# A change to a kernel

A Trainium2 kernel in Tile for eight cores. Each change is traced through the code before it is run; then its result is given, and at the end why.

## The inputs

From the reference program:

~~~python
kernel_name = 'mk_adj_seq_d2_adj_r2_b2ab8b'
~~~

The reference program's inputs, by name, type and shape, before any split over the cores:

~~~text
x: bfloat16 [16, 512, 256]
adj: bfloat16 [16, 512, 512]
L0_gnn_Wq: bfloat16 [256, 256]
L0_gnn_bq: bfloat16 [256]
L0_gnn_Wk: bfloat16 [256, 256]
L0_gnn_bk: bfloat16 [256]
L0_gnn_Wc: bfloat16 [256, 256]
L0_gnn_gamma: bfloat16 [256]
L0_gnn_beta: bfloat16 [256]
L1_gnn_Wq: bfloat16 [256, 256]
L1_gnn_bq: bfloat16 [256]
L1_gnn_Wk: bfloat16 [256, 256]
L1_gnn_bk: bfloat16 [256]
L1_gnn_Wv: bfloat16 [256, 256]
L1_gnn_bv: bfloat16 [256]
L1_gnn_Wo: bfloat16 [256, 256]
L1_gnn_bo: bfloat16 [256]
L1_gnn_gamma: bfloat16 [256]
L1_gnn_beta: bfloat16 [256]
~~~

## The kernel

This version passes the check below.

~~~python
import concourse.bass as bass
import concourse.tile as tile
from concourse import mybir
from concourse.libnrt import (
    TRN2_NUM_CORES_PER_NODE,
    PhysicalAddress,
    get_dma_mask_from_physical,
    logical_to_physical_core_id,
)
BF = mybir.dt.bfloat16
F32 = mybir.dt.float32
ACT = mybir.ActivationFunctionType
ALU = mybir.AluOpType
CORES = ("core_a", "core_b", "hbm")
NB = 2
P = 128
N = 512
D = 256
H = 8
DK = 32
T = N // P
DT = D // P
QH = 2
ORDER = {'qk00': 73.0, 'deg0': 9.1, 'S0': 112.9, 'm00': 135.4, 'm10': -52.7, 'e00': 38.8, 'P0': -9.7, 'sum0': -46.0, 'cx0': 6.9, 'z0': -8.7, 'yT0': 54.5, 'qk10': 69.5, 'v0': 136.5, 'lg0': -45.5, 'ex0': 142.0, 'wt0': 43.7, 'pv0': 126.8, 'o0': -45.9, 'oT0': -36.9, 'wo0': -7.9, 'var0': -21.7, 'fin0': -21.4, 'qk01': -5.9, 'deg1': 121.3, 'S1': 110.5, 'm01': 16.3, 'm11': 111.6, 'e01': 159.0, 'P1': 127.1, 'sum1': 55.4, 'cx1': 82.8, 'z1': 69.2, 'yT1': -2.3, 'qk11': -27.5, 'v1': -34.7, 'lg1': 142.3, 'ex1': -9.4, 'wt1': 59.6, 'pv1': 51.3, 'o1': -11.5, 'oT1': -36.3, 'wo1': -8.2, 'var1': 140.2, 'fin1': -1.9, 'woa0': 149.9, 'woa1': 143.9, 'woC': 140.5, 'cb': 129.9}
MASKS = ['VGVGVGGGVVVVVVVV', 'GVVVGVVVGVVGVVVV']
def input_shard_spec():
    return {"x": (CORES, None, None), "adj": (CORES, None, None)}
class Op:
    def __init__(self, eng, cost, fn, r=(), w=(), alloc=(), prio=0.0, avail=0.0):
        self.engs = eng
        self.costs = dict(zip(eng, cost if isinstance(cost, tuple) else (cost,)))
        self.fn, self.r, self.w = fn, list(r), list(w)
        self.alloc, self.prio, self.avail = list(alloc), prio, avail
        self.eng = self.start = self.end = None
class Plan:
    LAT = 150.0
    def __init__(self, slots):
        self.slots = dict(slots)
        self.ops = []
    def add(self, *a, **k):
        op = Op(*a, **k)
        op.idx = len(self.ops)
        self.ops.append(op)
        return op
    def solve(self):
        writers, users = {}, {}
        for op in self.ops:
            for k in op.r:
                assert k in writers, k
            op.deps = {o.idx for k in op.r + op.w for o in writers.get(k, [])}
            for k in op.w:
                writers.setdefault(k, []).append(op)
            for k in set(op.r + op.w):
                users.setdefault(k, []).append(op)
        busy = {}
        live = {}
        free = {t: [0.0] * n for t, n in self.slots.items()}
        todo = list(self.ops)
        order = []
        while todo:
            ready = []
            for op in todo:
                t, ok = op.avail, True
                for d in op.deps:
                    o = self.ops[d]
                    if o.end is None:
                        ok = False
                        break
                    t = max(t, o.end + self.LAT)
                if not ok:
                    continue
                need = {}
                for _, tag in op.alloc:
                    need[tag] = need.get(tag, 0) + 1
                for tag, n in need.items():
                    if len(free[tag]) < n:
                        ok = False
                        break
                    t = max(t, sorted(free[tag])[n - 1])
                if ok:
                    ready.append((t, op))
            assert ready, [o.w for o in todo[:10]]
            load = {}
            cands = {}
            for t, op in sorted(ready, key=lambda p: (p[1].prio, p[1].idx)):
                best = None
                for e in op.engs:
                    s = max(t, busy.get(e, 0.0))
                    q = max(s, busy.get(e, 0.0) + load.get(e, 0.0)) + op.costs[e]
                    if best is None or q < best[0]:
                        best = (q, e, s)
                q, e, s = best
                load[e] = load.get(e, 0.0) + op.costs[e]
                cands.setdefault(e, []).append((s, op))
            pick = None
            for e, lst in cands.items():
                now = min(s for s, _ in lst)
                op = min((o for s, o in lst if s <= now + 1e-6), key=lambda o: (o.prio, o.idx))
                if pick is None or now < pick[0]:
                    pick = (now, e, op)
            now, e, op = pick
            op.eng, op.start, op.end = e, now, now + op.costs[e]
            busy[e] = op.end
            for key, tag in op.alloc:
                free[tag].remove(min(free[tag]))
                live[key] = tag
            todo.remove(op)
            order.append(op)
            for k in set(op.r + op.w):
                if k in live and all(u.end is not None for u in users[k]):
                    free[live.pop(k)].append(max(u.end for u in users[k]) + self.LAT)
        order.sort(key=lambda o: (o.start, o.idx))
        return order
def kernel(tc, ins, outs):
    nc = tc.nc
    out = outs[0]
    from contextlib import ExitStack
    with ExitStack() as es:
        const = es.enter_context(tc.sbuf_pool(name="const", bufs=1))
        epool = es.enter_context(tc.sbuf_pool(name="epool", bufs=6))
        wpool = es.enter_context(tc.sbuf_pool(name="wpool", bufs=20))
        small = es.enter_context(tc.sbuf_pool(name="small", bufs=4))
        ps_l = es.enter_context(tc.psum_pool(name="ps_l", bufs=3))
        ps_m = es.enter_context(tc.psum_pool(name="ps_m", bufs=2))
        pools = {"lg": ps_l, "mm": ps_m}
        warm = const.tile([P, N], BF, name="warm")
        nc.vector.memset(warm[:], 0.0)
        xT_sb = [const.tile([P, DT, N], BF, name=f"xT{b}") for b in range(NB)]
        aT_sb = [const.tile([P, T, N], BF, name=f"aT{b}") for b in range(NB)]
        x_sb = [const.tile([P, T, D], BF, name=f"x{b}") for b in range(NB)]
        w = {}
        for nm in ("L0_gnn_Wq", "L0_gnn_Wk", "L0_gnn_Wc", "L1_gnn_Wo"):
            w[nm] = const.tile([P, DT, D], BF, name=nm)
        wT = {}
        for nm in ("L1_gnn_Wq", "L1_gnn_Wk", "L1_gnn_Wv"):
            wT[nm] = const.tile([P, DT, D], BF, name=nm + "T")
        def ldx(eng, b):
            eng.dma_start(out=x_sb[b][:], in_=ins["x"][b].rearrange("(t p) d -> p t d", p=P))
        def ldw(eng, nm):
            eng.dma_start(out=w[nm][:], in_=ins[nm].rearrange("(t p) d -> p t d", p=P))
        def ldT(dst, src):
            nc.sync.dma_start_transpose(out=dst[:], in_=src)
        colnames = ["L0_gnn_bq", "L0_gnn_gamma", "L0_gnn_beta", "L1_gnn_bq", "L1_gnn_bv", "L1_gnn_bo"]
        cols = const.tile([P, len(colnames), DT], BF, name="cols")
        def ldc(eng, i):
            with nc.allow_non_contiguous_dma(reason="small bias column"):
                eng.dma_start(out=cols[:, i, :], in_=ins[colnames[i]].rearrange("(t p) -> p t", p=P))
        gb = const.tile([P, 2, D], BF, name="gb")
        cbz = const.tile([P, 2, D], BF, name="cbz")
        e0m = const.tile([P, P], BF, name="e0m")
        ldT(xT_sb[0], ins["x"][0])
        ldw(nc.scalar, "L0_gnn_Wq")
        ldw(nc.scalar, "L0_gnn_Wk")
        ldc(nc.gpsimd, 0)
        ldT(aT_sb[0], ins["adj"][0])
        ldw(nc.scalar, "L0_gnn_Wc")
        ldx(nc.scalar, 0)
        ldT(xT_sb[1], ins["x"][1])
        for nm in ("L1_gnn_Wq", "L1_gnn_Wk", "L1_gnn_Wv"):
            ldT(wT[nm], ins[nm][:, :])
        ldT(aT_sb[1], ins["adj"][1])
        for i in (1, 2, 3, 4, 5):
            ldc(nc.gpsimd, i)
        ldx(nc.sync, 1)
        ldw(nc.sync, "L1_gnn_Wo")
        ident = const.tile([P, P], BF, name="ident")
        nc.gpsimd.memset(ident[:], 0.0)
        nc.gpsimd.affine_select(
            out=ident[:], in_=ident[:], pattern=[[-1, P]], compare_op=ALU.not_equal,
            fill=1.0, base=0, channel_multiplier=1,
        )
        cen = const.tile([P, DT, D], BF, name="cen")
        nc.gpsimd.memset(cen[:], -1.0 / D)
        nc.gpsimd.affine_select(
            out=cen[:], in_=cen[:], pattern=[[P, DT], [-1, D]], compare_op=ALU.not_equal,
            fill=1.0 - 1.0 / D, base=0, channel_multiplier=1,
        )
        for i, nm in enumerate(("L1_gnn_gamma", "L1_gnn_beta")):
            nc.gpsimd.dma_start(out=gb[:, i, :], in_=ins[nm].rearrange("(o d) -> o d", o=1).to_broadcast([P, D]))
        colf = const.tile([P, len(colnames), DT], F32, name="colf")
        bvr = const.tile([P, 2, DT, P], BF, name="bvr")
        v_ext = [const.tile([P, T, H, DK + 1], BF, name=f"v{b}") for b in range(NB)]
        p_sb = [const.tile([P, T, D], BF, name=f"p{b}") for b in range(NB)]
        mhalf = const.tile([P, 2], F32, name="mhalf")
        ones = const.tile([P, 1], BF, name="ones")
        scr = const.tile([P, 1], F32, name="scr")
        nc.vector.memset(scr[:], 0.0)
        nc.scalar.activation(scr[:], scr[:], ACT.Exp)
        nc.vector.memset(mhalf[:], -0.5)
        nc.vector.memset(ones[:], 1.0)
        nc.vector.memset(e0m[:], 0.0)
        nc.vector.memset(e0m[0:1, :], 1.0)
        nc.vector.memset(cbz[:], 0.0)
        for b in range(NB):
            nc.vector.memset(v_ext[b][:, :, :, DK : DK + 1], 1.0)
        woC = const.tile([P, DT, D], BF, name="woC")
        plan = Plan({"lg": 3, "mm": 2})
        PS = {}
        C = 0.52
        def add(eng, cost, fn, r=(), w=(), alloc=(), prio=0.0, avail=0.0):
            if eng[0] == "Q":
                eng = (eng,)
            def emit(e):
                for key, tag, shape, dt in alloc:
                    PS[key] = pools[tag].tile(shape, dt, name="ps_" + tag, tag=tag)
                if len(eng) > 1:
                    fn(e)
                else:
                    fn()
            plan.add(eng, cost, emit, r=r, w=w, alloc=[(a[0], a[1]) for a in alloc], prio=prio, avail=avail)
        def copy(eng, dst, src):
            if eng == "A":
                nc.scalar.copy(dst, src)
            elif eng == "V":
                nc.vector.tensor_copy(dst, src)
        def affine(eng, dst, src, scale, bias):
            if eng == "A":
                nc.scalar.activation(dst, src, ACT.Identity, bias=bias, scale=1.0 if scale is None else scale)
            elif scale is None:
                nc.vector.tensor_scalar(dst, src, bias, None, ALU.add)
            else:
                nc.vector.tensor_scalar(dst, src, scale, bias, ALU.mult, ALU.add)
        for key, t in (("xT0", 3250), ("L0_gnn_Wq", 3700), ("L0_gnn_Wk", 4100), ("bq", 3400), ("aT0", 6050), ("L0_gnn_Wc", 6500),
                       ("x0", 7000), ("xT1", 7500), ("L1_gnn_WqT", 8500), ("L1_gnn_WkT", 9600), ("L1_gnn_WvT", 10800), ("aT1", 13000),
                       ("x1", 14000), ("L1_gnn_Wo", 14500), ("cols", 8500), ("gb", 17500), ("ident", 11000), ("cen", 13000)):
            add("L", 0.0, lambda: None, w=[key], avail=t)
        def warmup():
            for _ in range(7):
                nc.tensor.matmul(PS["warm"][:], lhsT=warm[:, 0:P], rhs=warm[:], start=True, stop=True)
        add("T", 3500, warmup, w=["warm"], alloc=[("warm", "mm", [P, N], F32)], prio=-10)
        add("V", 100, lambda: nc.vector.tensor_copy(colf[:, 0:1, :], cols[:, 0:1, :]), r=["bq"], w=["bqf"], prio=0)
        add("G", 150, lambda: nc.gpsimd.tensor_copy(colf[:, 1:, :], cols[:, 1:, :]), r=["cols"], w=["colf"], prio=0)
        add("G", 560, lambda: nc.gpsimd.tensor_copy(bvr[:], cols[:, 4:6, :].unsqueeze(3).to_broadcast([P, 2, DT, P])),
            r=["cols"], w=["bvr"], prio=30)
        def wo_prep():
            for di in range(DT):
                for do in range(DT):
                    nc.tensor.matmul(PS["woC"][:, di, :], lhsT=w["L1_gnn_Wo"][:, do, di * P : (di + 1) * P], rhs=cen[:, do, :],
                                     start=(do == 0), stop=(do == DT - 1))
        add("T", 1024 * C, wo_prep, r=["L1_gnn_Wo", "cen"], w=["woCp"], alloc=[("woC", "mm", [P, DT, D], F32)], prio=ORDER["woC"])
        plan.ops[-1].w.append("woC")
        add("AV", (478, 598), lambda e: copy(e, woC[:], PS["woC"][:]), r=["woC"], w=["woCs"], prio=ORDER["woC"])
        def prep_c():
            k = 0
            for t in range(DT):
                for lh, rh in ((bvr[:, 0, t, :], woC[:, t, :]), (bvr[:, 1, t, :], cen[:, t, :])):
                    nc.tensor.matmul(PS["cb"][:], lhsT=lh, rhs=rh, start=(k == 0), stop=(k == 2 * DT - 1))
                    k += 1
        add("T", 1024 * C, prep_c, r=["bvr", "woCs"], w=["cb"], alloc=[("cb", "mm", [P, D], F32)], prio=ORDER["cb"])
        add("AV", (480, 600), lambda e: copy(e, cbz[0:1], PS["cb"][0:1, :].unsqueeze(1).to_broadcast([1, 2, D])), r=["cb"], w=["cbz"], prio=ORDER["cb"])
        rc0 = const.tile([P, NB, T], F32, name="rc0")
        rc1 = const.tile([P, NB, QH, 2, 2, 4], F32, name="rc1")
        box = []
        def groups(b, qh):
            return [[0], [1]] if (b, qh) == (NB - 1, QH - 1) else [[0, 1]]
        chunks = [(b, qh, ts) for b in range(NB) for qh in range(QH) for ts in groups(b, qh)]
        every = [const.tile([P, 8, len(ts), D], BF, name=f"every{i}") for i, (_, _, ts) in enumerate(chunks)]
        ov = out.rearrange("(r b) (t p) d -> b p r t d", b=NB, p=P)
        node_ids = range(TRN2_NUM_CORES_PER_NODE)
        phys = [[logical_to_physical_core_id(lg, parity, trn_type="TRN2") for lg in node_ids] for parity in range(2)]
        arms = TRN2_NUM_CORES_PER_NODE * (1 if phys[0] == phys[1] else 2)
        def gather(b, qh, ts, fin):
            k = chunks.index((b, qh, ts))
            cc = box[0]
            sem, dst = cc.sems[k], every[k]
            t0 = 2 * qh + ts[0]
            for arm in tc.SwitchCoreId([mybir.EngineType.Pool, mybir.EngineType.SP], n=arms):
                table = phys[arm.node_id_4 & 1]
                rank = arm.logical % 8
                root = arm.logical - rank
                if rank:
                    pa = PhysicalAddress.from_phys(table[root])
                    cc.remote_dma(dst[:, rank], fin[:], remote_sem=sem, pid=pa.pnc, routing_id=pa.rid,
                                  dma_engine_mask=get_dma_mask_from_physical(table[arm.logical], table[root]))
                else:
                    if k == 0:
                        cc.wait_entry_barrier(synchronizes=[])
                    total = sum(get_dma_mask_from_physical(table[root + r], table[root]).bit_count() for r in range(1, 8))
                    nc.sync.dma_start(out=ov[b][:, 0, t0 : t0 + len(ts)], in_=fin[:])
                    cc.wait_inc(sem, total, acquire=[dst[:]])
                    for i in range(len(ts)):
                        nc.sync.dma_start(out=ov[b][:, 1:8, t0 + i], in_=dst[:, 1:8, i, :])
        def build(b, masks, S):
            x, xT, aT = x_sb[b], xT_sb[b], aT_sb[b]
            s = str(b)
            def tile_(shape, name, dt=BF):
                return const.tile(shape, dt, name=name + s)
            qT0, kT0 = tile_([P, DT, N], "qT0"), tile_([P, DT, N], "kT0")
            m0, m1 = tile_([P, T, N], "m0"), tile_([P, T, N], "m1")
            e0 = tile_([P, T, N], "e0")
            s0, z = tile_([P, T, D], "s0"), tile_([P, T, D], "z")
            yT = tile_([P, DT, N], "yT")
            qT, kT = tile_([P, DT, N], "qT1"), tile_([P, DT, N], "kT1")
            o, oT = tile_([P, T, D], "o"), tile_([P, DT, N], "oT")
            mv0, rs0 = tile_([P, T, 2], "mv0", F32), tile_([P, T], "rstd0", F32)
            mv1, rs1 = tile_([P, T, 2], "mv1", F32), tile_([P, T], "rstd1", F32)
            for do in range(DT):
                for dst, nm, i in ((qT0, "L0_gnn_Wq", 0), (kT0, "L0_gnn_Wk", 1)):
                    key = f"pj0{s}{do}{i}"
                    def pe(do=do, nm=nm, key=key):
                        for di in range(DT):
                            nc.tensor.matmul(PS[key][:], lhsT=w[nm][:, di, do * P : (do + 1) * P], rhs=xT[:, di, :],
                                             start=(di == 0), stop=(di == DT - 1))
                    add("T", 1024 * C, pe, r=["xT" + s, nm], w=[key], alloc=[(key, "mm", [P, N], F32)], prio=S["qk0"])
                    if i == 0:
                        add("AV", (571, 658),
                            lambda e, dst=dst, do=do, key=key: affine(e, dst[:, do, :], PS[key][:], None, colf[:, 0, do : do + 1]),
                            r=[key, "bqf"], w=["qk0" + s], prio=S["qk0"])
                    else:
                        add("AV", (478, 598), lambda e, dst=dst, do=do, key=key: copy(e, dst[:, do, :], PS[key][:]),
                            r=[key], w=["qk0" + s], prio=S["qk0"])
            for kp in range(2):
                sl = slice(2 * kp, 2 * kp + 2)
                add("V", 350, lambda sl=sl: nc.vector.tensor_scalar(m0[:, sl, :], aT[:, sl, :], 0.0, None, ALU.not_equal),
                    r=["aT" + s], w=[f"m0{s}{kp}"], prio=S["m0"])
                add("VG", (350, 1010), lambda e, sl=sl: (nc.vector if e == "V" else nc.gpsimd).tensor_scalar(
                    m1[:, sl, :], aT[:, sl, :], 3e38, 1e-8, ALU.min, ALU.max),
                    r=["aT" + s], w=[f"m1{s}{kp}"], prio=S["m1"])
            for kp in range(2):
                key = f"S{s}{kp}"
                def pe(kp=kp, key=key):
                    for i in range(2):
                        kt = kp * 2 + i
                        for di in range(DT):
                            nc.tensor.matmul(PS[key][:, i, :], lhsT=kT0[:, di, kt * P : (kt + 1) * P], rhs=qT0[:, di, :],
                                             start=(di == 0), stop=(di == DT - 1))
                add("T", 2048 * C, pe, r=["qk0" + s], w=[key], alloc=[(key, "lg", [P, 2, N], F32)], prio=S["S"])
                er = f"er0{s}{kp}"
                def ex(key=key, er=er):
                    PS[er] = epool.tile([P, 2, N], BF, name="er")
                    nc.scalar.activation(PS[er][:], PS[key][:], ACT.Exp, scale=1.0 / 16.0)
                add("A", 904, ex, r=[key], w=[er], prio=S["S"])
                sl = slice(2 * kp, 2 * kp + 2)
                add("V", 602, lambda sl=sl, er=er: nc.vector.tensor_mul(e0[:, sl, :], PS[er][:], m0[:, sl, :]),
                    r=[er, f"m0{s}{kp}"], w=["e0" + s], prio=S["e0"])
            for t2 in range(2):
                key = f"P{s}{t2}"
                def pe(t2=t2, key=key):
                    for i in range(2):
                        t = t2 * 2 + i
                        for di in range(DT):
                            nc.tensor.matmul(PS[key][:, i, :], lhsT=xT[:, di, t * P : (t + 1) * P], rhs=w["L0_gnn_Wc"][:, di, :],
                                             start=(di == 0), stop=(di == DT - 1))
                add("T", 1024 * C, pe, r=["xT" + s, "L0_gnn_Wc"], w=[key], alloc=[(key, "mm", [P, 2, D], F32)], prio=S["P"])
                add("AV", (478, 598), lambda e, t2=t2, key=key: copy(e, p_sb[b][:, 2 * t2 : 2 * t2 + 2, :], PS[key][:]),
                    r=[key], w=["P" + s], prio=S["P"])
            dz = tile_([P, T], "dz", F32)
            rc = rc0[:, b, :]
            def count(src, key):
                for t in range(T):
                    for kt in range(T):
                        nc.tensor.matmul(PS[key][:, t : t + 1], lhsT=src[:, kt, t * P : (t + 1) * P], rhs=ones[:],
                                         start=(kt == 0), stop=(kt == T - 1))
            dk, sk = "deg" + s, "sum" + s
            add("T", 16 * 28, lambda: count(m0, dk), r=[f"m0{s}0", f"m0{s}1"], w=[dk], alloc=[(dk, "mm", [P, T], F32)], prio=S["deg"])
            add("V", 75, lambda: nc.vector.tensor_scalar(dz[:], PS[dk][:], 0.0, None, ALU.is_equal), r=[dk], w=["dz" + s], prio=S["m0"])
            add("T", 16 * 28, lambda: count(e0, sk), r=["e0" + s], w=[sk], alloc=[(sk, "mm", [P, T], F32)], prio=S["sum"])
            def recip():
                nc.vector.tensor_add(rc, PS[sk][:], dz[:])
                nc.vector.reciprocal(rc, rc)
            add("V", 270, recip, r=[sk, "dz" + s], w=["rc" + s], prio=S["sum"])
            for u in range(2):
                key = f"cx{s}{u}"
                def pe(u=u, key=key):
                    for i in range(2):
                        t = 2 * u + i
                        for kt in range(T):
                            nc.tensor.matmul(PS[key][:, i, :], lhsT=e0[:, kt, t * P : (t + 1) * P], rhs=p_sb[b][:, kt, :],
                                             start=(kt == 0), stop=(kt == T - 1))
                add("T", 2048 * C, pe, r=["e0" + s, "P" + s], w=[key], alloc=[(key, "mm", [P, 2, D], F32)], prio=S["cx"])
                def post(u=u, key=key):
                    for i in range(2):
                        t = 2 * u + i
                        nc.vector.scalar_tensor_tensor(s0[:, t, :], PS[key][:, i, :], rc[:, t : t + 1], x[:, t, :], ALU.mult, ALU.add)
                    st = [small.tile([P, 6], F32, name="st") for _ in range(2)]
                    for i in range(2):
                        nc.vector.bn_stats(st[i][:], s0[:, 2 * u + i, :])
                    for i in range(2):
                        nc.vector.bn_aggr(mv0[:, 2 * u + i, :], st[i][:])
                add("V", 1740, post, r=[key, "rc" + s, "x" + s], w=[f"s0{s}{u}"], prio=S["cx"])
                def rst(sl=slice(2 * u, 2 * u + 2)):
                    nc.gpsimd.tensor_scalar(rs0[:, sl], mv0[:, sl, 1], 1.0, 1e-5, ALU.mult, ALU.add)
                    nc.gpsimd.tensor_tensor(rs0[:, sl], rs0[:, sl], mhalf[:], ALU.pow)
                add("G", 950, rst, r=[f"s0{s}{u}"], w=[f"rs0{s}{u}"], prio=-1)
                def zz(e, u=u):
                    ts = slice(2 * u, 2 * u + 2)
                    if e == "G":
                        nm = small.tile([P, 2], F32, name="nm")
                        nc.gpsimd.tensor_scalar(nm[:], mv0[:, ts, 0], -1.0, 0.0, ALU.mult, ALU.add)
                        nc.gpsimd.tensor_tensor(nm[:], nm[:], rs0[:, ts], ALU.mult)
                    for i in range(2):
                        t = 2 * u + i
                        if e == "G":
                            nc.gpsimd.tensor_scalar(z[:, t, :], s0[:, t, :], rs0[:, t : t + 1], nm[:, i : i + 1], ALU.mult, ALU.add)
                        else:
                            nc.vector.tensor_scalar(z[:, t, :], s0[:, t, :], mv0[:, t, 0:1], rs0[:, t : t + 1], ALU.subtract, ALU.mult)
                add("VG", (520, 1650), zz, r=[f"rs0{s}{u}"], w=[f"z{s}{u}"], prio=S["z"])
            for dt in range(DT):
                key = f"zTp{s}{dt}"
                def pe(dt=dt, key=key):
                    for t in range(T):
                        nc.tensor.transpose(PS[key][:, t, :], z[:, t, dt * P : (dt + 1) * P], ident[:])
                add("T", 4 * 128 * C, pe, r=[f"z{s}0", f"z{s}1", "ident"], w=[key], alloc=[(key, "mm", [P, T, P], BF)], prio=S["yT"])
                add("AV", (664, 420),
                    lambda e, dt=dt, key=key: affine(e, yT[:, dt, :], PS[key][:].rearrange("p a b -> p (a b)"),
                                                     colf[:, 1, dt : dt + 1], colf[:, 2, dt : dt + 1]),
                    r=[key, "colf"], w=["yT" + s], prio=S["yT"])
            for do in range(DT):
                for dst, nm, i in ((qT, "L1_gnn_Wq", 0), (kT, "L1_gnn_Wk", 1)):
                    key = f"pj1{s}{do}{i}"
                    def pe(do=do, nm=nm, key=key):
                        for di in range(DT):
                            nc.tensor.matmul(PS[key][:], lhsT=wT[nm][:, di, do * P : (do + 1) * P], rhs=yT[:, di, :],
                                             start=(di == 0), stop=(di == DT - 1))
                    add("T", 1024 * C, pe, r=["yT" + s, nm + "T"], w=[key], alloc=[(key, "mm", [P, N], F32)], prio=S["qk1"] + do)
                    if i == 0:
                        add("AV", (571, 658),
                            lambda e, dst=dst, do=do, key=key: affine(e, dst[:, do, :], PS[key][:], None, colf[:, 3, do : do + 1]),
                            r=[key, "colf"], w=[f"qk1{s}{do}"], prio=S["qk1"] + do)
                    else:
                        add("AV", (478, 598), lambda e, dst=dst, do=do, key=key: copy(e, dst[:, do, :], PS[key][:]),
                            r=[key], w=[f"qk1{s}{do}"], prio=S["qk1"] + do)
            for t2 in range(2):
                key = f"vp{s}{t2}"
                def pe(t2=t2, key=key):
                    for i in range(2):
                        t = t2 * 2 + i
                        for di in range(DT):
                            nc.tensor.matmul(PS[key][:, i, :], lhsT=yT[:, di, t * P : (t + 1) * P], rhs=wT["L1_gnn_Wv"][:, di, :],
                                             start=(di == 0), stop=(di == DT - 1))
                add("T", 1024 * C, pe, r=["yT" + s, "L1_gnn_WvT"], w=[key], alloc=[(key, "mm", [P, 2, D], F32)], prio=S["v"])
                add("AV", (490, 620), lambda e, t2=t2, key=key: copy(e, v_ext[b][:, 2 * t2 : 2 * t2 + 2, :, 0:DK],
                                                                   PS[key][:].rearrange("p t (h d) -> p t h d", h=H)),
                    r=[key], w=["v" + s], prio=S["v"])
            n = 0
            for qh in range(QH):
                for g in range(2):
                    p2 = (qh * 2 + g) * 4
                    for kp in range(2):
                        ks = [f"lg{s}{qh}{g}{kp}{i}" for i in range(2)]
                        def pe(qh=qh, g=g, kp=kp, ks=ks):
                            for i in range(2):
                                kt = 2 * kp + i
                                for j in range(4):
                                    r = j * DK
                                    nc.tensor.matmul(PS[ks[j // 2]][:, j % 2, i * D : (i + 1) * D],
                                                     lhsT=kT[r : r + DK, g, kt * P : (kt + 1) * P],
                                                     rhs=qT[r : r + DK, g, qh * D : (qh + 1) * D], start=True, stop=True)
                        add("T", 520, pe, r=[f"qk1{s}{g}"], w=ks, alloc=[(k, "lg", [P, 2, N], F32) for k in ks],
                            prio=S["lg"] + p2 + kp)
                        for i in range(2):
                            k = ks[i]
                            def ex(k=k):
                                PS["er" + k] = epool.tile([P, 2, N], BF, name="er")
                                nc.scalar.activation(PS["er" + k][:], PS[k][:], ACT.Exp, scale=float(DK) ** -0.5)
                            add("A", 904, ex, r=[k], w=["er" + k], prio=S["ex"] + p2 + kp)
                            def mask(e, k=k, kp=kp, qh=qh):
                                PS["wt" + k] = wpool.tile([P, 2, 2, D], BF, name="wt")
                                m = m1[:, 2 * kp : 2 * kp + 2, qh * D : (qh + 1) * D].unsqueeze(1).to_broadcast([P, 2, 2, D])
                                eng = nc.vector if e == "V" else nc.gpsimd
                                eng.tensor_mul(PS["wt" + k][:], PS["er" + k][:].rearrange("p h (k q) -> p h k q", k=2), m)
                            which = masks[n % len(masks)]
                            n += 1
                            add(which, {"V": (602,), "G": (2300,), "VG": (602, 2300)}[which],
                                mask if len(which) > 1 else (lambda mask=mask, which=which: mask(which)),
                                r=["er" + k, f"m1{s}{kp}"], w=[f"wt{s}{qh}{g}"], prio=S["wt"] + p2 + kp)
                    for ti, ts in enumerate(groups(b, qh)):
                        nt = len(ts)
                        key = f"pv{s}{qh}{g}{ti}"
                        def pv(qh=qh, g=g, key=key, ts=ts):
                            for i, t in enumerate(ts):
                                for j in range(4):
                                    for kt in range(T):
                                        wt = PS[f"wtlg{s}{qh}{g}{kt//2}{j//2}"]
                                        nc.tensor.matmul(PS[key][:, i, j, :], lhsT=wt[:, j % 2, kt % 2, t * P : (t + 1) * P],
                                                         rhs=v_ext[b][:, kt, g * 4 + j, :], start=(kt == 0), stop=(kt == T - 1))
                        add("T", nt * 16 * 28, pv, r=[f"wt{s}{qh}{g}", "v" + s], w=[key],
                            alloc=[(key, "mm", [P, nt, 4, DK + 1], F32)], prio=S["pv"] + p2)
                        def nrm(qh=qh, g=g, key=key, ts=ts):
                            rc = rc1[:, b, qh, g, ts[0] : ts[-1] + 1]
                            nc.vector.reciprocal(rc, PS[key][:, :, :, DK])
                            nc.vector.tensor_mul(
                                o[:, 2 * qh + ts[0] : 2 * qh + ts[-1] + 1, g * P : (g + 1) * P].rearrange("p t (h d) -> p t h d", h=4),
                                PS[key][:, :, :, 0:DK], rc.unsqueeze(3).to_broadcast([P, len(ts), 4, DK]))
                        add("V", 310 + 135 * nt, nrm, r=[key], w=[f"o{s}{qh}{g}{ti}"], prio=S["o"] + p2)
                        tk = f"oTp{s}{qh}{g}{ti}"
                        def tr(qh=qh, g=g, tk=tk, ts=ts):
                            for i, t in enumerate(ts):
                                nc.tensor.transpose(PS[tk][:, i, :], o[:, 2 * qh + t, g * P : (g + 1) * P], ident[:])
                        add("T", nt * 128 * C, tr, r=[f"o{s}{qh}{g}{ti}"], w=[tk], alloc=[(tk, "mm", [P, nt, P], BF)], prio=S["oT"] + p2)
                        add("AV", (60 + 104 * nt, 65 + 70 * nt), lambda e, qh=qh, g=g, tk=tk, ts=ts: copy(
                            e, oT[:, g, qh * D + ts[0] * P : qh * D + (ts[-1] + 1) * P], PS[tk][:].rearrange("p a b -> p (a b)")),
                            r=[tk], w=[f"oT{s}{qh}{g}{ti}"], prio=S["oT"] + p2)
                for ti, ts in enumerate(groups(b, qh)):
                    nt = len(ts)
                    wk = f"wo{s}{qh}{ti}"
                    ab = slice(2 * qh + ts[0], 2 * qh + ts[-1] + 1)
                    def wo(half, qh=qh, wk=wk, ts=ts):
                        if half == 0:
                            nc.tensor.matmul(PS[wk][:].rearrange("p a b -> p (a b)"), lhsT=e0m[:],
                                             rhs=cbz[:, 0 : len(ts), :].rearrange("p a b -> p (a b)"), start=True, stop=False)
                        for i, t in enumerate(ts):
                            q = slice((2 * qh + t) * P, (2 * qh + t + 1) * P)
                            if half == 0:
                                for di in range(DT):
                                    nc.tensor.matmul(PS[wk][:, i, :], lhsT=yT[:, di, q], rhs=cen[:, di, :], start=False, stop=False)
                            nc.tensor.matmul(PS[wk][:, i, :], lhsT=oT[:, half, q], rhs=woC[:, half, :], start=False,
                                             stop=(half == 1 and i == len(ts) - 1))
                    add("T", nt * 4 * 256 * C, lambda wo=wo: wo(0), r=[f"oT{s}{qh}0{ti}", "woCs", "cbz", "yT" + s], w=[wk],
                        alloc=[(wk, "mm" if nt == 2 else "lg", [P, nt, D], F32)], prio=S["woa"] + p2)
                    add("T", nt * 256 * C, lambda wo=wo: wo(1), r=[f"oT{s}{qh}1{ti}"], w=[wk], prio=S["wo"] + p2)
                    for i, t in enumerate(ts):
                        def var(e, t=2 * qh + t, i=i, wk=wk):
                            if e == "A":
                                junk = small.tile([P, D], BF, name="junk")
                                nc.scalar.activation(junk[:], PS[wk][:, i, :], ACT.Square, scale=1.0 / 16.0, accum_out=mv1[:, t, 1:2])
                            else:
                                st = small.tile([P, 6], F32, name="st")
                                nc.vector.bn_stats(st[:], PS[wk][:, i, :])
                                nc.vector.bn_aggr(mv1[:, t, :], st[:])
                        add("AV", (360, 540), var, r=[wk], w=[f"mv1{s}{qh}{ti}"], prio=S["var"] + p2)
                    def rst1(sl=ab, nt=nt):
                        nc.gpsimd.tensor_scalar(rs1[:, sl], mv1[:, sl, 1], 1.0, 1e-5, ALU.mult, ALU.add)
                        nc.gpsimd.tensor_tensor(rs1[:, sl], rs1[:, sl], mhalf[:, 0:nt], ALU.pow)
                    add("G", 600 + 170 * nt, rst1, r=[f"mv1{s}{qh}{ti}"], w=[f"rs1{s}{qh}{ti}"], prio=-1)
                    t1 = tile_([P, 2, D], f"t1{qh}{ti}_")
                    def sc1(qh=qh, wk=wk, t1=t1, ts=ts):
                        for i, t in enumerate(ts):
                            t = 2 * qh + t
                            nc.vector.scalar_tensor_tensor(t1[:, i, :], PS[wk][:, i, :], rs1[:, t : t + 1], gb[:, 0, :], ALU.mult, ALU.mult)
                    add("V", 396 * nt, sc1, r=[wk, f"rs1{s}{qh}{ti}", "gb"], w=[f"t1{s}{qh}{ti}"], prio=S["fin"] + p2)
                    fin = tile_([P, nt, D], f"fin{qh}{ti}_")
                    def sc2(e, t1=t1, fin=fin, nt=nt):
                        (nc.vector if e == "V" else nc.gpsimd).tensor_add(fin[:], t1[:, 0:nt, :], gb[:, 1:2, :].to_broadcast([P, nt, D]))
                    add("VG", (65 + 135 * nt, 60 + 510 * nt), sc2, r=[f"t1{s}{qh}{ti}"], w=[f"fin{s}{qh}{ti}"], prio=S["fin"] + p2)
                    add("G", 350, lambda qh=qh, ts=ts, fin=fin: gather(b, qh, ts, fin), r=[f"fin{s}{qh}{ti}"], w=[f"out{s}{qh}{ti}"], prio=-2)
                    add("R", 500 + 1030 * nt, lambda: None, r=[f"out{s}{qh}{ti}"], w=[f"arr{s}{qh}{ti}"], prio=0)
                    add(f"Q{s}{qh}{ti}", 1000, lambda: None, r=[f"arr{s}{qh}{ti}"], w=[f"iss{s}{qh}{ti}"], prio=0)
                    add("D", 1460 * nt, lambda: None, r=[f"iss{s}{qh}{ti}"], w=[f"dma{s}{qh}{ti}"], prio=0)
        for b in range(NB):
            build(b, MASKS[b], {k[:-1]: v for k, v in ORDER.items() if k[-1] == str(b)})
        order = plan.solve()
        with tc.collective(replica_groups=[list(range(8))], shared_outs=[e[:] for e in every], sems=len(chunks)) as cc:
            box.append(cc)
            with tc.manual_schedule():
                for op in order:
                    op.fn(op.eng)
~~~

## The check

Each version is built for the chip and then run in the instruction-level simulator with its race detector on. The run must end, and the outputs must be finite and agree with the reference within bounds. A version can fail by a data race, a semaphore race, a deadlock, NaN or inf, wrong values, a read of memory that it has not written, or a refusal by the build. The simulator fills memory that was never written with NaN and refuses most reads of bytes that still belong to an earlier tile. Tile gives a tile its slot at its first write; tiles of one tag take their slots in the order in which the code first writes them, while other ready work may be reordered; a deadlock over slots is found when the kernel is built.

## Change 1, to the kernel above

~~~diff
--- before.py
+++ after.py
@@ -123,6 +123,7 @@
         ps_l = es.enter_context(tc.psum_pool(name="ps_l", bufs=3))
         ps_m = es.enter_context(tc.psum_pool(name="ps_m", bufs=2))
         pools = {"lg": ps_l, "mm": ps_m}
+        es.enter_context(tc.manual_schedule())
         warm = const.tile([P, N], BF, name="warm")
         nc.vector.memset(warm[:], 0.0)
         xT_sb = [const.tile([P, DT, N], BF, name=f"xT{b}") for b in range(NB)]
@@ -183,6 +184,8 @@
         p_sb = [const.tile([P, T, D], BF, name=f"p{b}") for b in range(NB)]
         mhalf = const.tile([P, 2], F32, name="mhalf")
         ones = const.tile([P, 1], BF, name="ones")
+        floor = const.tile([P, 1, 1], F32, name="floor")
+        nc.vector.memset(floor[:], 1e-8)
         scr = const.tile([P, 1], F32, name="scr")
         nc.vector.memset(scr[:], 0.0)
         nc.scalar.activation(scr[:], scr[:], ACT.Exp)
@@ -195,6 +198,10 @@
             nc.vector.memset(v_ext[b][:, :, :, DK : DK + 1], 1.0)
         woC = const.tile([P, DT, D], BF, name="woC")
         plan = Plan({"lg": 3, "mm": 2})
+        closing = ExitStack()
+        def join():
+            box.append(closing.enter_context(tc.collective(
+                replica_groups=[list(range(8))], shared_outs=[e[:] for e in every], sems=len(chunks))))
         PS = {}
         C = 0.52
         def add(eng, cost, fn, r=(), w=(), alloc=(), prio=0.0, avail=0.0):
@@ -222,12 +229,13 @@
                 nc.vector.tensor_scalar(dst, src, scale, bias, ALU.mult, ALU.add)
         for key, t in (("xT0", 3250), ("L0_gnn_Wq", 3700), ("L0_gnn_Wk", 4100), ("bq", 3400), ("aT0", 6050), ("L0_gnn_Wc", 6500),
                        ("x0", 7000), ("xT1", 7500), ("L1_gnn_WqT", 8500), ("L1_gnn_WkT", 9600), ("L1_gnn_WvT", 10800), ("aT1", 13000),
-                       ("x1", 14000), ("L1_gnn_Wo", 14500), ("cols", 8500), ("gb", 17500), ("ident", 11000), ("cen", 13000)):
+                       ("x1", 14000), ("L1_gnn_Wo", 14500), ("cols", 9000), ("gb", 9500), ("ident", 6000), ("cen", 7000)):
             add("L", 0.0, lambda: None, w=[key], avail=t)
         def warmup():
             for _ in range(7):
                 nc.tensor.matmul(PS["warm"][:], lhsT=warm[:, 0:P], rhs=warm[:], start=True, stop=True)
         add("T", 3500, warmup, w=["warm"], alloc=[("warm", "mm", [P, N], F32)], prio=-10)
+        add("G", 1100, join, w=["joined"], prio=-100, avail=14000)
         add("V", 100, lambda: nc.vector.tensor_copy(colf[:, 0:1, :], cols[:, 0:1, :]), r=["bq"], w=["bqf"], prio=0)
         add("G", 150, lambda: nc.gpsimd.tensor_copy(colf[:, 1:, :], cols[:, 1:, :]), r=["cols"], w=["colf"], prio=0)
         add("G", 560, lambda: nc.gpsimd.tensor_copy(bvr[:], cols[:, 4:6, :].unsqueeze(3).to_broadcast([P, 2, DT, P])),
@@ -313,8 +321,8 @@
                 sl = slice(2 * kp, 2 * kp + 2)
                 add("V", 350, lambda sl=sl: nc.vector.tensor_scalar(m0[:, sl, :], aT[:, sl, :], 0.0, None, ALU.not_equal),
                     r=["aT" + s], w=[f"m0{s}{kp}"], prio=S["m0"])
-                add("VG", (350, 1010), lambda e, sl=sl: (nc.vector if e == "V" else nc.gpsimd).tensor_scalar(
-                    m1[:, sl, :], aT[:, sl, :], 3e38, 1e-8, ALU.min, ALU.max),
+                add("VG", (350, 2080), lambda e, sl=sl: nc.vector.tensor_scalar(m1[:, sl, :], aT[:, sl, :], 1e-8, None, ALU.max)
+                    if e == "V" else nc.gpsimd.tensor_tensor(m1[:, sl, :], aT[:, sl, :], floor[:].to_broadcast([P, 2, N]), ALU.max),
                     r=["aT" + s], w=[f"m1{s}{kp}"], prio=S["m1"])
             for kp in range(2):
                 key = f"S{s}{kp}"
@@ -533,15 +541,13 @@
                     def sc2(e, t1=t1, fin=fin, nt=nt):
                         (nc.vector if e == "V" else nc.gpsimd).tensor_add(fin[:], t1[:, 0:nt, :], gb[:, 1:2, :].to_broadcast([P, nt, D]))
                     add("VG", (65 + 135 * nt, 60 + 510 * nt), sc2, r=[f"t1{s}{qh}{ti}"], w=[f"fin{s}{qh}{ti}"], prio=S["fin"] + p2)
-                    add("G", 350, lambda qh=qh, ts=ts, fin=fin: gather(b, qh, ts, fin), r=[f"fin{s}{qh}{ti}"], w=[f"out{s}{qh}{ti}"], prio=-2)
+                    add("G", 350, lambda qh=qh, ts=ts, fin=fin: gather(b, qh, ts, fin), r=[f"fin{s}{qh}{ti}", "joined"], w=[f"out{s}{qh}{ti}"], prio=-2)
                     add("R", 500 + 1030 * nt, lambda: None, r=[f"out{s}{qh}{ti}"], w=[f"arr{s}{qh}{ti}"], prio=0)
                     add(f"Q{s}{qh}{ti}", 1000, lambda: None, r=[f"arr{s}{qh}{ti}"], w=[f"iss{s}{qh}{ti}"], prio=0)
                     add("D", 1460 * nt, lambda: None, r=[f"iss{s}{qh}{ti}"], w=[f"dma{s}{qh}{ti}"], prio=0)
         for b in range(NB):
             build(b, MASKS[b], {k[:-1]: v for k, v in ORDER.items() if k[-1] == str(b)})
         order = plan.solve()
-        with tc.collective(replica_groups=[list(range(8))], shared_outs=[e[:] for e in every], sems=len(chunks)) as cc:
-            box.append(cc)
-            with tc.manual_schedule():
-                for op in order:
-                    op.fn(op.eng)
+        with closing:
+            for op in order:
+                op.fn(op.eng)
~~~

### Trace

1. The hunks, in order:
   - `es.enter_context(tc.manual_schedule())` now precedes the prologue, so memsets, loads and constants keep the written order per engine.
   - `floor`, `[P, 1, 1]` F32 in `const`, is written by a VectorE memset of 1e-8.
   - `closing` and `join()` enter `tc.collective` with `every` as shared outputs and `len(chunks)` semaphores.
   - Modelled arrival times of `cols`, `gb`, `ident` and `cen` shrink.
   - A "G" op for `join` is added, key `joined`, `prio=-100, avail=14000`.
   - `m1` loses the `min` with 3e38. VectorE takes one op; GpSimd takes `tensor_tensor` against `floor`, at modelled cost 2080.
   - `gather` reads `joined`.
   - The emission loop runs under `with closing:`, and the inner `manual_schedule` goes.

2. Can the written prologue order block itself? On sync: `ldT(xT_sb[0])`, `aT_sb[0]`, `xT_sb[1]`, three weights, `aT_sb[1]`, then `ldx(nc.sync, 1)` and `L1_gnn_Wo`. Each writes a tile of its own in a one-buffer pool and reads only DRAM. On scalar: Wq, Wk, Wc and x0 loads, then the Exp of `scr`, which waits for `nc.vector.memset(scr[:], 0.0)`. VectorE before that has only the memsets of `warm`, `floor` and `scr`. On gpsimd: column loads, `ident` and `cen` memset then `affine_select`, then the `gb` loads. No prologue wait points at a later instruction of a queue that is itself waiting. Semaphores for these dependencies still come from the access history; only the ordering is fixed. Closed, no cycle.

3. Are crossbar transposes exposed? All `ldT` calls issue from `nc.sync`, one stream; the Trainium skill's DMA page names two different streams as the corrupting case. Its hang page adds that remote writes, semaphore-only ones included, must be kept apart from transposes. `join` may raise such signals on entry. Tile serialises transposes against remote sends, so at worst Pool waits at `join` until the transposes have landed. The transposes wait for nothing Pool does later, so that wait ends. The value 14000 is only a modelled time and is not what orders them.

4. Do the names in `join` exist when it runs? `every`, `chunks` and `box` are assigned in `kernel` after `join` is defined. The call comes from `op.fn(op.eng)` after `plan.solve()`, when all three are bound. For `eng="G"`, `len(eng) > 1` is false, so `emit` calls `fn()` with no argument, matching `def join()`. Its `alloc` is empty. Closed.

5. Does any gather run before `box` is filled? `gather` reads `cc = box[0]`. Its op has `r=[f"fin{s}{qh}{ti}", "joined"]`, and `join` is added before `build`, so `assert k in writers` holds. `solve` takes `t = max(t, o.end + self.LAT)`: join starts no earlier than 14000 and ends no earlier than 15100, so a gather starts at 15250 or later. The sort by `o.start` puts `join` first for the first chunk, for a middle one and for the last. With `NB=2, QH=2` the chunks are (0,0), (0,1), (1,0), (1,1,[0]), (1,1,[1]): five semaphores and five `every` tiles, as before.

6. Is the handshake altered? The root still runs `cc.wait_entry_barrier(synchronizes=[])` at `k == 0`, then `cc.wait_inc(sem, total, acquire=[dst[:]])`. Senders still call `cc.remote_dma(... remote_sem=sem ...)`. A sender may enter its collective earlier than the root does; the ready signals are what peers wait for. Every core emits the same order, and nothing before `join` on any core waits for a peer, so no circle across cores appears. No local instruction writes `every`, so later entry leaves no unannounced local access. The inside of `tc.collective` is not printed, so its behaviour under `manual_schedule` is a remaining uncertainty.

7. Is the exit nested properly? `with closing:` ends inside the outer `ExitStack`, so the collective closes after all ops are emitted, then `manual_schedule`, then the pools. The exit of the collective is now inside the manual region, following the last gather in program order. `closing` is empty when `with closing:` begins, but an `ExitStack` accepts entries while open. Closed.

8. Is the GpSimd `m1` legal and equal? Output `m1[:, sl, :]` is `[128, 2, 512]` BF, `aT` likewise, and `floor[:].to_broadcast([P, 2, N])` steps zero over 2 and 512. All three are in SBUF, so the PSUM ban on GpSimd is not touched. `floor` is written whole by the VectorE memset before its first read, a tracked dependency. At `kp=0` the slice is 0:2 and at `kp=1` it is 2:4, so all four blocks get written. The F32 floor gives the same 1e-8, rounded only at the BF write. The VectorE form with `None` as second scalar has the shape already used for `m0`.

9. Can dropping `min` with 3e38 change values? It alters only elements above 3e38. The inputs come from `setup_float32`, whose body is not printed; an adjacency holding such values or inf would be needed for a difference. For ordinary finite weights `max(a, 1e-8)` is identical. The suspicion closes for finite draws.

10. Do earlier `avail` values break a read? They feed only the plan. `cen` is used by `wo_prep` through `nc.tensor.matmul`, and the tracked write holds the real instruction back. An optimistic time costs a stall on TensorE, not a stale read.

11. Can the new order deadlock over slots? PSUM: "lg" is 3 tiles of two banks, "mm" is 2 of one bank, 8 banks in all. `solve` takes a slot only when every user of an earlier tile has been placed, so emission respects them. `epool` (6) and `wpool` (20) are outside the plan. `MASKS[0]` sends exponentials 1, 3, 5, 6, 7 to GpSimd at 2300 each. Counting from the first exponential, number 7 ends near 8·904 = 7232 and its mask starts near 1808 + 4·2300 = 11008. The exponential six later starts near 13·904 = 11752, so the mask is emitted first. Join's 1100 or an `m1` at 2080 on "G" could reverse those two. Even then a cycle needs a Pool op ahead of that mask that waits for ScalarE work behind the exponential, such as a `rst1` fed by a late `var`. For `wt`, one batch holds 16 tiles of 20, and each group's `pv` frees 4. A cycle is possible in principle, but no printed line forces one.

12. SBUF growth is `floor` alone, 4 bytes per partition before padding. No neighbouring write is affected.

13. Weighing: no certain fault was found. The riskiest new access is the remote write into `every` after the late entry, closed by the `"joined"` read of `gather` together with the ready signals that peers wait for. Lesser risks are a slot cycle in `epool` from the shifted plan, and a builder objection to the collective inside the manual region. The forecast is a pass.

Verdict before the run: it passes the check (chance of passing: 77 in 100).

### Result

The version was refused by the build.

~~~text
AssertionError: tensor_tensor on nc.gpsimd: max with in0 dt.bfloat16, in1 dt.float32 and out dt.bfloat16 has no Pool-engine datapath: with a floating-point out the Pool engine runs only pow, or add, subtract and mult on floating-point inputs (neuron-cc: NCC_IBIR766 "the Pool engine only supports pow/add/subtract/mult for float TensorTensor", or NCC_IXCG966 / NCC_IXCG083 when in0 is a 32- or 64-bit integer); use nc.vector.tensor_tensor
~~~

## Trying a fix

The message refuses a `tensor_tensor` on `nc.gpsimd`: max, in0 bfloat16, in1 float32, out bfloat16. Only the new Pool form of `m1` fits: in0 is `aT[:, sl, :]`, in1 is `floor[:].to_broadcast([P, 2, N])`, out is `m1[:, sl, :]`. The op names "VG", so `solve` gave at least one `m1` half to "G", and the `else` arm was built. With a floating-point out, Pool's `tensor_tensor` runs only pow, add, subtract and mult; the change's rewrite of this arm set the refusal off. The other printed Pool calls use pow, mult, add or `tensor_mul`, all allowed. A repair must supply the 1e-8 floor without max in a two-tensor op on Pool. The earlier two-scalar `tensor_scalar` does so and keeps the Pool choice; VectorE keeps its single max. `floor` then has no reader.

~~~diff
--- before.py
+++ after.py
@@ -185,6 +185,4 @@
         mhalf = const.tile([P, 2], F32, name="mhalf")
         ones = const.tile([P, 1], BF, name="ones")
-        floor = const.tile([P, 1, 1], F32, name="floor")
-        nc.vector.memset(floor[:], 1e-8)
         scr = const.tile([P, 1], F32, name="scr")
         nc.vector.memset(scr[:], 0.0)
@@ -322,6 +320,6 @@
                 add("V", 350, lambda sl=sl: nc.vector.tensor_scalar(m0[:, sl, :], aT[:, sl, :], 0.0, None, ALU.not_equal),
                     r=["aT" + s], w=[f"m0{s}{kp}"], prio=S["m0"])
-                add("VG", (350, 2080), lambda e, sl=sl: nc.vector.tensor_scalar(m1[:, sl, :], aT[:, sl, :], 1e-8, None, ALU.max)
-                    if e == "V" else nc.gpsimd.tensor_tensor(m1[:, sl, :], aT[:, sl, :], floor[:].to_broadcast([P, 2, N]), ALU.max),
+                add("VG", (350, 1010), lambda e, sl=sl: nc.vector.tensor_scalar(m1[:, sl, :], aT[:, sl, :], 1e-8, None, ALU.max)
+                    if e == "V" else nc.gpsimd.tensor_scalar(m1[:, sl, :], aT[:, sl, :], 3e38, 1e-8, ALU.min, ALU.max),
                     r=["aT" + s], w=[f"m1{s}{kp}"], prio=S["m1"])
             for kp in range(2):
~~~

No Pool `tensor_tensor` with max remains, and the restored form stood in the passing version, though whether its plan chose "G" is not shown. Both arms agree for finite adjacency values up to 3e38. The modelled cost returns to 1010, so the planned order may shift; an `epool` slot cycle stays possible. The refusal came before the late `join` inside the manual region was fully tested, which is the main hidden risk. A pass is more likely than not. Chance of passing: 74 in 100.

The patched version passed the check.

The run confirms that the version without the Pool max in `tensor_tensor` passes; it was not run on a chip. The patch cures the fault, but gives up part of the change: the Pool arm keeps `min` with 3e38. Whether its plan uses that arm is not shown. Pinning `m1` to "V" is another place to mend. "The other printed Pool calls use pow, mult, add or `tensor_mul`" is false: `affine_select`, `memset` and `tensor_copy` also run there; it holds for the two-tensor calls.

## Why change 1 failed

The deciding rule is the one the message states for a Pool `tensor_tensor`, and the builder applies it as soon as such a call is emitted, so it bites only when `plan.solve()` gives an `m1` op to "G". Which of the four ops landed there is not shown. Before the change, the Pool arm took its limits as the scalars of a `tensor_scalar`, and that form kept it outside the rule wherever the planner put the op.

On a chip. The build refuses this version, so no program exists and nothing reaches a chip.

The trace in hindsight. Step 8 went wrong. It asked "Is the GpSimd `m1` legal and equal?" and closed on shapes, SBUF placement and the write of `floor`, without testing whether the operator exists in that instruction. The switch from `tensor_scalar` to `tensor_tensor` was visible in the diff.

Step 13 repeats the error: "no certain fault was found". Its named risks lay elsewhere. The patched version keeps `join`, the `"joined"` read and the outer `manual_schedule`, and none of the three risks failed in that run. Its modelled `m1` cost on GpSimd is 1010 and not 2080, so its plan may differ from the refused one, and the slot order of the refused plan was not itself run.

Step 1 misreads one number. It says that the modelled arrival times of `cols`, `gb`, `ident` and `cen` shrink, but that of `cols` grows from 8500 to 9000; the other three shrink. The refusal does not turn on it.

To carry over. When an edit puts a `tensor_tensor` on GpSimd, whether it was a `tensor_scalar` there before or ran on another engine, check the operator and the dtypes against what that instruction runs there: by the message, a floating-point output allows only pow, or add, subtract and mult on floating-point inputs. Check every arm of an op that the planner may place on either engine.
